# A change to a kernel

A Trainium2 kernel in Tile. Each change is traced through the code before it is run; then its result is given, and at the end why.

## The inputs

The reference program's inputs, by name, type and shape:

~~~text
L0_attn_a_x: float32 [4, 1024, 256]
L0_attn_a_kernel: float32 [3, 16, 256, 64]
L0_attn_a_WO: float32 [1, 1024, 256]
L0_attn_b_w_down_q: float32 [128, 256]
L0_attn_b_w_down_kv: float32 [128, 256]
L0_attn_b_w_up_q: float32 [1024, 128]
L0_attn_b_w_up_k: float32 [1024, 128]
L0_attn_b_w_up_v: float32 [1024, 128]
L0_attn_b_w_out: float32 [256, 1024]
L0_attn_b_ln_scale: float32 [256]
L0_attn_b_ln_bias: float32 [256]
L0_ffn_w1: float32 [256, 1024]
L0_ffn_b1: float32 [1024]
L0_ffn_w2: float32 [1024, 256]
L0_ffn_b2: float32 [256]
~~~

## The kernel

This version passes the check below. Lines that stand in the diff are not repeated here, as marked.

~~~python
from contextlib import ExitStack
import concourse.bass as bass
import concourse.tile as tile
from concourse import mybir
from concourse.bass import ts
from concourse.masks import make_identity
from concourse._compat import with_exitstack
F32 = mybir.dt.float32
AF = mybir.ActivationFunctionType
ALU = mybir.AluOpType
AX = mybir.AxisListType
PSUM = bass.MemoryType.PSUM
P = 128
B, S, D = 4, 1024, 256
H, DH = 16, 64
F = 1024
NC = D // P
NT = S // P
NF = F // P
QB = 512
NQB = S // QB
TQ = QB // P
SQ = 32
NG = P // SQ
HB = 2
NHB = NT // HB
LAG = 4
NK = 2 * NT + 1
POOL_DMA = 5
EPS = 1e-5
@with_exitstack
def hybrid_block_kernel(
    ctx: ExitStack,
    tc: tile.TileContext,
    x, wqkv_a, wo_a, wdq, wdkv, wuq, wuk, wuv, wo_b, ln_s, ln_b, w1, b1, w2, b2,
    rope_cos, rope_sin, out,
):
    nc = tc.nc
    ctx.enter_context(tc.manual_schedule())
    const = ctx.enter_context(tc.tile_pool(name="const", bufs=1))
# ... lines 41 to 46 stand in the diff
    for h in range(NQB):
        nc.sync.dma_start(xs[0][:, ts(h, TQ), :], xv[0, :, ts(h, TQ), :])
    ident = const.tile([P, P], F32, name="ident")
    make_identity(nc, ident)
    eps = const.tile([P, 1], F32, name="eps")
    nc.vector.memset(eps, EPS)
# ... lines 53 to 61 stand in the diff
    def scaling(name, blocks, again=False):
        where = {}
        for b, qb in blocks:
            for t in range(TQ):
                where[b, qb * TQ + t] = len(where)
        m = len(where)
        mv = const.tile([P, m, 2], F32, name=f"{name}_mv")
        rstd = const.tile([P, m], F32, name=f"{name}_rstd")
        shift = const.tile([P, m], F32, name=f"{name}_shift")
        more = const.tile([P, m], F32, name=f"{name}_more") if again else None
        def measure(b, t):
            stats = small.tile([P, 6], F32, tag="stats", name="stats")
            nc.vector.bn_stats(stats, xs[b][:, t, :])
            nc.vector.bn_aggr(mv[:, where[b, t], :], stats)
        def finish():
            nc.scalar.activation(rstd, mv[:, :, 1], AF.Sqrt, bias=eps)
            nc.vector.reciprocal(rstd, rstd)
            if again:
                nc.vector.tensor_mul(more, mv[:, :, 1], rstd)
                nc.vector.tensor_mul(more, more, rstd)
                nc.scalar.activation(more, more, AF.Sqrt, bias=eps)
                nc.vector.reciprocal(more, more)
            nc.vector.tensor_mul(shift, mv[:, :, 0], rstd)
            nc.vector.tensor_scalar_mul(shift, shift, -1.0)
        def get(b, t):
            i = slice(where[b, t], where[b, t] + 1)
            return shift[:, i], rstd[:, i], more[:, i] if again else None
        return measure, finish, {k: (lambda k=k: get(*k)) for k in where}
    def standardize(dst, src, shift, rstd):
        nc.scalar.activation(dst, src, AF.Identity, scale=rstd, bias=shift)
    def transposed(dst, src, c, affine=None):
        tr = ps_mm.tile([P, TQ, P], F32, tag="mm", name="tr")
        for t in range(TQ):
            nc.tensor.transpose(tr[:, t, :], src[:, t, ts(c, P)], ident)
        trf = tr.rearrange("p t q -> p (t q)")
        if affine is None:
            nc.scalar.copy(dst[:, c, :], trf)
        else:
            nc.scalar.activation(
                dst[:, c, :], trf, AF.Identity,
                scale=affine[0][:, c : c + 1], bias=affine[1][:, c : c + 1],
            )
    def paired(out, parts, first=True, last=True):
        for i, (lhsT, rhs) in enumerate(parts):
            for j in range(2):
                nc.tensor.matmul(
# ... lines 108 to 130 stand in the diff
            g, qs = steps[s]
            qT, kT = tiles[g]["qT"], tiles[g]["kT"]
            for j in range(2):
                sc[s, j] = ps_sc.tile([P, S], F32, tag="sc", name="sc")
            for m in range(S // 512):
                for j in range(2):
                    rows = slice(j * DH, (j + 1) * DH)
                    nc.tensor.matmul(
                        sc[s, j][:, ts(m, 512)], qT()[rows, ts(qs, P)], kT()[rows, ts(m, 512)],
                        start=True, stop=True,
                    )
        def exponentials(s, j):
            if j == 0:
                probs[s] = pp.tile([P, NK, NG, SQ], F32, tag="p", name="p")
                total[s] = small.tile([P, 2], F32, tag="total", name="total")
            nmax = small.tile([P, 1], F32, tag="nmax", name="nmax")
            nc.vector.tensor_reduce(nmax, sc[s, j], AX.X, ALU.max, negate=True)
            nc.scalar.activation(
                probs[s][:, ts(j, NT)].rearrange("p k c i -> p (k c i)"), sc.pop((s, j)), AF.Exp,
                bias=nmax, accum_out=total[s][:, j : j + 1],
            )
        def invert(s):
            t = total.pop(s)
            nc.vector.reciprocal(t, t)
            nc.scalar.copy(
                probs[s][:, 2 * NT].rearrange("p (j c) i -> p j (c i)", j=2),
                t.unsqueeze(2).to_broadcast([P, 2, DH]),
            )
# ... lines 159 to 165 stand in the diff
        squares = [(a, c) for a in range(NG) for c in range(NG)]
        def send(h, engine, which):
            if h not in pT:
                pT[h] = ptp.tile([P, NG, HB, NK, SQ], F32, tag="pT", name="pT")
            for a, c in which:
                engine.dma_start(pT[h][ts(c, SQ), a], T[h][ts(a, SQ), c])
        def weigh(h, part):
            v = tiles[HB * h // NT]["v"]()
            if part == 0:
                av[h] = ps_mm.tile([P, HB * P], F32, tag="mm", name="av")
            half = range(part * NT // 2, (part + 1) * NT // 2)
            paired(
                av[h], [(v[:, k], [pT[h][:, :, :, j * NT + k, :] for j in range(2)]) for k in half],
                first=(part == 0), last=(part == 1),
            )
            if part == 1:
                got = tmp.tile([P, HB * P], F32, tag="sums", name="sums")
                nc.scalar.copy(got, av.pop(h))
                oT[h] = otp.tile([P, HB * P], F32, tag="oT", name="oT")
                nc.gpsimd.tensor_tensor(
                    oT[h].rearrange("p (q a i) -> p a q i", a=NG, i=SQ),
                    got.rearrange("p (a q i) -> p a q i", a=NG, i=SQ),
                    pT.pop(h)[:, :, :, 2 * NT, :],
                    op=ALU.mult,
                )
        def project(h):
            g, t0 = divmod(HB * h, NT)
# ... lines 193 to 357 stand in the diff
                    nc.scalar.mul(dst, pq, scale_a)
                else:
                    nc.scalar.copy(dst, pq)
            def values(m):
                if m == 0:
                    made["v"] = vp.tile([P, NT, P], F32, tag="v", name="v")
                pv = ps_mm.tile([P, 2, P], F32, tag="mm", name="pv")
# ... lines 365 to 414 stand in the diff
            work = []
            for qb in range(NQB):
# ... lines 417 to 436 stand in the diff
                work += [(10 * qb + t, lambda t=t, f=first: f(t)) for t in range(TQ)]
                work += [(10 * qb + t + 2, lambda t=t, f=second: f(t)) for t in range(TQ)]
                work += [(10 * qb + 7 + 2 * c, lambda c=c, f=turned: f(c)) for c in range(NC)]
                work += [(3 * NT + 1 - 2 * i, lambda i=i, f=down: f(i)) for i in range(2)]
# ... lines 441 to 449 stand in the diff
            def rotate(i, qb):
                name, cols = ("qT", "kT")[i], ts(qb, QB)
                if qb == 0:
                    made[name] = qkp.tile([P, S], F32, tag=name, name=name)
                straight, dst = made[i, qb], made[name][:, cols]
                nc.gpsimd.tensor_mul(dst, straight, cos_sb[:, cols])
                nc.gpsimd.tensor_mul(straight, straight, sin_sb[:, cols])
                for r in range(2):
                    nc.gpsimd.dma_start(dst[r::2], straight[1 - r :: 2], accum_op=ALU.add)
            def values(qb):
                if qb == 0:
                    made["v"] = vp.tile([P, NT, P], F32, tag="v", name="v")
# ... lines 462 to 468 stand in the diff
                for qb in range(NQB):
                    k = 3 - 4 * i + 2 * qb
# ... lines 471 to 479 stand in the diff
    inv_freq = 1.0 / base ** (np.arange(0, DH, 2, dtype=np.float32) / DH)
    freqs = np.outer(np.arange(S, dtype=np.float32), inv_freq)
    cos = np.concatenate([np.cos(freqs), np.cos(freqs)], -1)[:, ::2]
    sin = np.concatenate([np.sin(freqs), np.sin(freqs)], -1)[:, ::2]
    cos = np.repeat(cos.T, 2, axis=0)
    sin = np.repeat(sin.T, 2, axis=0)
    sin[1::2] *= -1.0
    return cos.astype(np.float32), sin.astype(np.float32)
def kernel(**inputs):
    import numpy as np
    import concourse.bacc as bacc
    from concourse.bass_utils import run_bass_kernel_spmd
    given = {k: np.asarray(v) for k, v in inputs.items()}
    a, b, f = "L0_attn_a_", "L0_attn_b_", "L0_ffn_"
    cos, sin = _rope_tables()
    laid = {
        "x": given[a + "x"].reshape(B * S, D),
        "wqkv_a": given[a + "kernel"].transpose(0, 2, 1, 3).reshape(3, D, F),
        "wo_a": given[a + "WO"][0].reshape(DH, H, D).transpose(1, 0, 2).reshape(F, D),
        "wdq": given[b + "w_down_q"].T,
        "wdkv": given[b + "w_down_kv"].T,
        "wuq": given[b + "w_up_q"].T,
        "wuk": given[b + "w_up_k"].T,
        "wuv": given[b + "w_up_v"].T,
        "wo_b": given[b + "w_out"].T,
        "ln_s": given[b + "ln_scale"],
        "ln_b": given[b + "ln_bias"],
        "w1": given[f + "w1"],
        "b1": given[f + "b1"],
        "w2": given[f + "w2"],
        "b2": given[f + "b2"],
        "rope_cos": cos,
        "rope_sin": sin,
    }
    nc = bacc.Bacc("TRN2", target_bir_lowering=False, num_devices=1)
    arrays, args = {}, []
    for name, v in laid.items():
        arrays[f"in_{name}"] = v = np.ascontiguousarray(v)
        args.append(
            nc.dram_tensor(f"in_{name}", v.shape, mybir.dt.from_np(v.dtype), kind="ExternalInput").ap()
        )
    args.append(nc.dram_tensor("out_0", (B * S, D), F32, kind="ExternalOutput").ap())
    with tile.TileContext(nc) as tc:
        hybrid_block_kernel(tc, *args)
    r = run_bass_kernel_spmd(nc, [arrays], core_ids=[0])
    return r.results[0]["out_0"].reshape(B, S, D)
~~~

## The check

Each version is built for the chip and then run in the instruction-level simulator with its race detector on. The run must end, and the outputs must be finite and agree with the reference within bounds. A version can fail by a data race, a semaphore race, a deadlock, NaN or inf, wrong values, a read of memory that it has not written, or a refusal by the build. The simulator fills memory that was never written with NaN and refuses most reads of bytes that still belong to an earlier tile. Tile gives a tile its slot at its first write; tiles of one tag take their slots in the order in which the code first writes them, while other ready work may be reordered; a deadlock over slots is found when the kernel is built.

## Change 1, to the kernel above

~~~diff
--- before.py
+++ after.py
@@ -41,6 +41,10 @@
     small = ctx.enter_context(tc.tile_pool(name="small", bufs=6))
     ps_sc = ctx.enter_context(tc.tile_pool(name="ps_sc", bufs=3, space=PSUM))
     ps_mm = ctx.enter_context(tc.tile_pool(name="ps_mm", bufs=2, space=PSUM))
+    pool = lambda name, bufs: ctx.enter_context(tc.tile_pool(name=name, bufs=bufs))
+    pp, tp, ptp, otp, tmp = pool("p", 2), pool("T", 2), pool("pT", 2), pool("oT", 1), pool("tmp", 1)
+    lowp, highp, xnp, rp = pool("low", 2), pool("high", 2), pool("xn", 1), pool("rope", 2)
+    qkp, vp, wp, wop = pool("qk", 2), pool("v", 2), pool("wp", 2), pool("wo", 2)
     xv = x.rearrange("(b t p) d -> b p t d", p=P, t=NT)
     ov = out.rearrange("(b t p) d -> b p t d", p=P, t=NT)
     xs = [const.tile([P, NT, D], F32, tag=f"x{b}", name=f"x{b}") for b in range(B)]
@@ -53,9 +57,23 @@
     b1_sb = const.tile([P, NF], F32, name="b1_sb")
     lns_sb = const.tile([P, NC], F32, name="lns_sb")
     lnb_sb = const.tile([P, NC], F32, name="lnb_sb")
+    w1_sb = const.tile([P, NC, F], F32, name="w1_sb")
+    w2_sb = const.tile([P, NF, D], F32, name="w2_sb")
+    b2_sb = const.tile([P, D], F32, name="b2_sb")
+    wd_sb = const.tile([P, 2, NC, P], F32, name="wd_sb")
+    cos_sb = const.tile([P, S], F32, name="cos_sb")
+    sin_sb = const.tile([P, S], F32, name="sin_sb")
     def load_rest():
         for b in range(1, B):
             nc.sync.dma_start(xs[b], xv[b])
+        nc.gpsimd.dma_start(w1_sb, w1.rearrange("(c p) f -> p c f", p=P))
+        nc.gpsimd.dma_start(w2_sb, w2.rearrange("(c p) d -> p c d", p=P))
+        nc.gpsimd.dma_start(b2_sb, b2.partition_broadcast(P))
+        for i, w in enumerate((wdq, wdkv)):
+            nc.gpsimd.dma_start(wd_sb[:, i], w.rearrange("(c p) r -> p c r", p=P))
+        for j in range(2):
+            nc.gpsimd.dma_start(cos_sb[j * DH : (j + 1) * DH, :], rope_cos)
+            nc.gpsimd.dma_start(sin_sb[j * DH : (j + 1) * DH, :], rope_sin)
         nc.gpsimd.dma_start(b1_sb, b1.rearrange("(c p) -> p c", p=P))
         nc.gpsimd.dma_start(lns_sb, ln_s.rearrange("(c p) -> p c", p=P))
         nc.gpsimd.dma_start(lnb_sb, ln_b.rearrange("(c p) -> p c", p=P))
@@ -108,23 +126,26 @@
                     out[ts(j, DH)], lhsT[:, ts(j, DH)], rhs[j],
                     start=(first and i == 0), stop=(last and i == len(parts) - 1),
                 )
-    def attention(prep_batch, prep_pair, wo_sb, stack, others=()):
-        pool = lambda name, bufs: stack.enter_context(tc.tile_pool(name=name, bufs=bufs))
-        pp, tp, ptp, otp, tmp = pool("p", 2), pool("T", 2), pool("pT", 2), pool("oT", 2), pool("tmp", 1)
+    def attention(prep_batch, prep_pair, wo):
         pairs = [(b, pr) for b in range(B) for pr in range(NF)]
         steps = [(g, qs) for g in range(len(pairs)) for qs in range(NT)]
         n = len(steps)
-        pieces = {}
-        for k, f in others:
-            pieces.setdefault(k, []).append(f)
-        tiles = {}
+        pieces, first = {}, []
+        tiles, wos = {}, {}
+        def load_out(g):
+            wos[g] = wop.tile([P, D], F32, tag="wo", name="wo")
+            nc.gpsimd.dma_start(wos[g], wo[ts(pairs[g][1], P), :])
         for g, (b, pr) in enumerate(pairs):
-            if pr == 0:
-                for k, f in prep_batch(b):
-                    pieces.setdefault(NT * g - 4 * NT + k if g else -2, []).append(f)
-            tiles[g], work = prep_pair(b, pr)
+            for k, f in prep_batch(b) if pr == 0 else ():
+                first.append(f) if g == 0 else pieces.setdefault(NT * g - 4 * NT + k, []).append(f)
+            tiles[g], load, work = prep_pair(b, pr)
+            if g < 2:
+                first.insert(g, load)
+            else:
+                pieces.setdefault(NT * g - NT - 4, []).append(load)
+            pieces.setdefault(NT * g - 1, []).append(lambda g=g: load_out(g))
             for k, f in work:
-                pieces.setdefault(NT * g - NT + k if g else -2, []).append(f)
+                first.append(f) if g == 0 else pieces.setdefault(NT * g - NT + k, []).append(f)
         av = {}
         sc, probs, total, T, pT, oT = {}, {}, {}, {}, {}, {}
         def scores(s):
@@ -159,7 +180,9 @@
         def turn(s):
             h, q = divmod(s, HB)
             if q == 0:
-                T[h] = tp.tile([P, NG, HB, NK, SQ], F32, tag="T", name="T")
+                T[h] = tp.tile([P, NG * HB * NK * SQ], F32, tag="T", name="T").rearrange(
+                    "p (c q k i) -> p c q k i", c=NG, q=HB, k=NK
+                )
             nc.vector.transpose(
                 T[h][:, :, q, :, :].rearrange("p c k i -> p k c i"), probs.pop(s)
             )
@@ -193,165 +216,183 @@
             b, pr = pairs[g]
             po = ps_mm.tile([P, HB, D], F32, tag="mm", name="po")
             for t in range(HB):
-                paired(po[:, t, :], [(oT[h][:, ts(t, P)], [wo_sb[:, pr, :]] * 2)])
+                paired(po[:, t, :], [(oT[h][:, ts(t, P)], [wos[g]] * 2)])
             oT.pop(h)
             got = tmp.tile([P, HB, D], F32, tag="tmp", name="got")
             nc.scalar.copy(got, po)
             xd = xs[b][:, t0 : t0 + HB, :]
             nc.gpsimd.tensor_add(xd, xd, got)
-        for s in range(-2, n + LAG + 1):
-            h, part = divmod(s - LAG, HB)
-            ahead = 0 <= s + 1 < n
-            if 0 <= s < n:
-                invert(s)
-            if ahead:
-                scores(s + 1)
-                exponentials(s + 1, 0)
-            if part == 0 and 0 <= s // HB - 1 < n // HB:
-                send(s // HB - 1, nc.gpsimd, squares[len(squares) - POOL_DMA :])
-                T.pop(s // HB - 1)
-            if part == 0 and 0 <= h - 1 < n // HB:
-                project(h - 1)
-            if 0 <= h < n // HB:
-                weigh(h, part)
-            if ahead:
-                exponentials(s + 1, 1)
-            if 0 <= s < n:
-                turn(s)
-            if part == 1 and 0 <= s < n:
-                send(s // HB, nc.sync, squares[: len(squares) - POOL_DMA])
-            for f in pieces.get(s, ()):
-                f()
-    def ffn(store, behind=None):
-        with tc.tile_pool(name="fw", bufs=1) as fw, tc.tile_pool(name="fx", bufs=2) as fx, \
-                tc.tile_pool(name="fh", bufs=2) as fh, tc.tile_pool(name="fg", bufs=2) as fg:
-            w1_sb = fw.tile([P, NC, F], F32, name="w1_sb")
-            w2_sb = fw.tile([P, NF, D], F32, name="w2_sb")
-            b2_sb = fw.tile([P, D], F32, name="b2_sb")
-            nc.gpsimd.dma_start(b2_sb, b2.partition_broadcast(P))
-            nc.gpsimd.dma_start(w1_sb, w1.rearrange("(c p) f -> p c f", p=P))
-            nc.gpsimd.dma_start(w2_sb, w2.rearrange("(c p) d -> p c d", p=P))
-            blocks = [(b, qb) for b in range(B) for qb in range(NQB)]
-            factors = {}
-            def measure(which):
-                m = len(which) * TQ
-                stats = fw.tile([P, m, 6], F32, name=f"stats{which[0]}")
-                mv = fw.tile([P, m, 2], F32, name=f"mv{which[0]}")
-                rstd = fw.tile([P, m], F32, name=f"rstd{which[0]}")
-                for i, n in enumerate(which):
-                    b, qb = blocks[n]
+        def steps_with(others):
+            for k, f in others:
+                pieces.setdefault(k, []).append(f)
+            for s in range(-1, n + LAG + 1):
+                h, part = divmod(s - LAG, HB)
+                ahead = 0 <= s + 1 < n
+                if 0 <= s < n:
+                    invert(s)
+                if ahead:
+                    scores(s + 1)
+                    exponentials(s + 1, 0)
+                if part == 0 and 0 <= s // HB - 1 < n // HB:
+                    send(s // HB - 1, nc.gpsimd, squares[len(squares) - POOL_DMA :])
+                    T.pop(s // HB - 1)
+                if part == 0 and 0 <= h - 1 < n // HB:
+                    project(h - 1)
+                if 0 <= h < n // HB:
+                    weigh(h, part)
+                if ahead:
+                    exponentials(s + 1, 1)
+                if 0 <= s < n:
+                    turn(s)
+                if part == 1 and 0 <= s < n:
+                    send(s // HB, nc.sync, squares[: len(squares) - POOL_DMA])
+                for f in pieces.get(s, ()):
+                    f()
+        return first, steps_with
+    blocks = [(b, qb) for b in range(B) for qb in range(NQB)]
+    class Rows:
+        def __init__(self, name, sets, again=False):
+            self.finish, self.get, self.by = [], {}, {}
+            for i, which in enumerate(sets):
+                measure, finish, get = scaling(f"{name}{i}", which, again)
+                self.finish.append(finish)
+                self.get.update(get)
+                self.by.update({k: measure for k in get})
+        def measure(self, n, t):
+            b, t = blocks[n][0], blocks[n][1] * TQ + t
+            self.by[b, t](b, t)
+        def factors(self, n, t):
+            return self.get[blocks[n][0], blocks[n][1] * TQ + t]()
+    def ffn(rows, store):
+        xn, hT, gT, po = {}, {}, {}, {}
+        def normed(n):
+            b, qb = blocks[n]
+            xn[n] = xnp.tile([P, TQ, D], F32, tag="xn", name="xn")
+            for t in range(TQ):
+                xt = xs[b][:, qb * TQ + t, :]
+                standardize(xn[n][:, t, :], xt, *rows.factors(n, t)[:2])
+                nc.gpsimd.tensor_add(xt, xt, b2_sb)
+        def turned(n):
+            hT[n] = lowp.tile([P, NC, QB], F32, tag="low", name="hT")
+            for c in range(NC):
+                transposed(hT[n], xn[n], c)
+        def up(n, f):
+            if f == 0:
+                gT[n] = tp.tile([P, NG * HB * NK * SQ], F32, tag="T", name="gT")[
+                    :, : NF * QB
+                ].rearrange("p (f q) -> p f q", f=NF)
+            ph = ps_sc.tile([P, QB], F32, tag="sc", name="ph")
+            for c in range(NC):
+                nc.tensor.matmul(
+                    ph, w1_sb[:, c, ts(f, P)], hT[n][:, c, :],
+                    start=(c == 0), stop=(c == NC - 1),
+                )
+            nc.scalar.activation(gT[n][:, f, :], ph, AF.Gelu, bias=b1_sb[:, f : f + 1])
+        def down(n, t):
+            b, qb = blocks[n]
+            if t % 2 == 0:
+                po[n] = ps_mm.tile([P, 2, D], F32, tag="mm", name="po")
+            for f in range(NF):
+                nc.tensor.matmul(
+                    po[n][:, t % 2, :], gT[n][:, f, ts(t, P)], w2_sb[:, f, :],
+                    start=(f == 0), stop=(f == NF - 1),
+                )
+            if t % 2:
+                t0 = qb * TQ + t - 1
+                xd = xs[b][:, t0 : t0 + 2, :]
+                nc.vector.tensor_add(xd, xd, po[n])
+                if store:
+                    nc.sync.dma_start(ov[b, :, t0 : t0 + 2, :], xd)
+        return normed, turned, up, down
+    def ffn_between(rows, store, n_steps, nxt=None, prologue=(), ramp=None):
+        normed, turned, up, down = ffn(rows, store)
+        prologue = list(prologue)
+        n = n_steps
+        ends = [(n - 20 + i, lambda i=i: rows.measure(i // TQ, i % TQ)) for i in range(2 * TQ)]
+        ends += [(n - 2, lambda: rows.finish[0]()), (n - 2, lambda: normed(0)), (n - 1, lambda: turned(0))]
+        ends += [(n - 1 + (0, 0, 0, 1, 2, 2, 3, 3)[f], lambda f=f: up(0, f)) for f in range(NF)]
+        ends += [(n, lambda: normed(1))]
+        ends += [(n + 1, lambda m=m, t=t: rows.measure(m, t)) for m in range(2, 6) for t in range(TQ)]
+        ends += [(n + 2, lambda: rows.finish[1]()), (n + 3, lambda: turned(1)), (n + 4, lambda: down(0, 0))]
+        def rest():
+            for t in range(1, TQ):
+                down(0, t)
+            for m in range(1, len(blocks)):
+                for f in range(NF):
+                    up(m, f)
+                    if f == 1 and m + 1 < len(blocks):
+                        normed(m + 1)
+                    if f == 2 and m == 1:
+                        for i in range(2 * TQ):
+                            rows.measure(6 + i // TQ, i % TQ)
+                    if f == 3 and nxt:
+                        for t in range(TQ):
+                            nxt.measure(m - 1, t) if m <= 6 else None
+                    if f == 4 and m == 3:
+                        rows.finish[2]()
+                        if nxt:
+                            nxt.finish[0]()
+                    if m >= 4 and prologue:
+                        prologue.pop(0)()
+                if m + 1 < len(blocks):
+                    turned(m + 1)
                     for t in range(TQ):
-                        nc.vector.bn_stats(stats[:, i * TQ + t, :], xs[b][:, qb * TQ + t, :])
-                        nc.vector.bn_aggr(mv[:, i * TQ + t, :], stats[:, i * TQ + t, :])
-                    factors[n] = mv[:, ts(i, TQ), :], rstd[:, ts(i, TQ)]
-                def finish():
-                    nc.scalar.activation(rstd, mv[:, :, 1], AF.Sqrt, bias=eps)
-                    nc.vector.reciprocal(rstd, rstd)
-                return finish
-            def normed(n):
-                b, qb = blocks[n]
-                xb = xs[b][:, ts(qb, TQ), :]
-                xn = fx.tile([P, TQ, D], F32, tag="xn", name="xn")
-                mv, rstd = factors[n]
+                        down(m, t)
+            while prologue:
+                prologue.pop(0)()
+            if nxt:
+                nxt.finish[1]()
+            else:
                 for t in range(TQ):
-                    nc.vector.tensor_scalar(
-                        xn[:, t, :], xb[:, t, :], mv[:, t, 0:1], rstd[:, t : t + 1],
-                        op0=ALU.subtract, op1=ALU.mult,
-                    )
-                    nc.gpsimd.tensor_add(xb[:, t, :], xb[:, t, :], b2_sb)
-                return xn
-            def turned(xn):
-                hT = fh.tile([P, NC, QB], F32, tag="hT", name="hT")
-                for c in range(NC):
-                    transposed(hT, xn, c)
-                return hT
-            measure([0])()
-            xn = normed(0)
-            second = measure([1])
-            hT = turned(xn)
-            second()
-            rest = None
-            for n, (b, qb) in enumerate(blocks):
-                more = n + 1 < len(blocks)
-                if more:
-                    xn = normed(n + 1)
-                if n == 0:
-                    rest = measure(list(range(2, len(blocks))))
-                gT = fg.tile([P, NF, QB], F32, tag="gT", name="gT")
-                for f in range(NF):
-                    ph = ps_sc.tile([P, QB], F32, tag="sc", name="ph")
-                    for c in range(NC):
-                        nc.tensor.matmul(
-                            ph, w1_sb[:, c, ts(f, P)], hT[:, c, :],
-                            start=(c == 0), stop=(c == NC - 1),
-                        )
-                    nc.scalar.activation(gT[:, f, :], ph, AF.Gelu, bias=b1_sb[:, f : f + 1])
-                if n == 0:
-                    rest()
-                if behind:
-                    behind(n)
-                if more:
-                    hT = turned(xn)
-                for t2 in range(TQ // 2):
-                    po = ps_mm.tile([P, 2, D], F32, tag="mm", name="po")
-                    for t in range(2):
-                        for f in range(NF):
-                            nc.tensor.matmul(
-                                po[:, t, :], gT[:, f, ts(2 * t2 + t, P)], w2_sb[:, f, :],
-                                start=(f == 0), stop=(f == NF - 1),
-                            )
-                    t0 = qb * TQ + 2 * t2
-                    xd = xs[b][:, t0 : t0 + 2, :]
-                    nc.vector.tensor_add(xd, xd, po)
-                    if store:
-                        nc.sync.dma_start(ov[b, :, t0 : t0 + 2, :], xd)
-    with ExitStack() as st:
-        pool = lambda name, bufs: st.enter_context(tc.tile_pool(name=name, bufs=bufs))
-        wa, hp, xp, qkp, vp = pool("wa", 1), pool("ha", 2), pool("xa", 1), pool("qk", 2), pool("v", 2)
-        wqkv_sb = wa.tile([P, 3, NC, F], F32, name="wqkv_sb")
-        wo_sb = wa.tile([P, NF, D], F32, name="wo_sb")
-        for i in (1, 0, 2):
-            nc.gpsimd.dma_start(wqkv_sb[:, i], wqkv_a[i].rearrange("(c p) f -> p c f", p=P))
-        nc.gpsimd.dma_start(wo_sb, wo_a.rearrange("(c p) d -> p c d", p=P))
-        load_rest()
+                    down(len(blocks) - 1, t)
+        last = [(t - 1, lambda t=t: down(len(blocks) - 1, t)) for t in range(TQ)]
+        if nxt:
+            last += [
+                (12 + 2 * i, lambda i=i: nxt.measure(6 + i // TQ, i % TQ)) for i in range(2 * TQ)
+            ] + [(30, lambda: nxt.finish[2]())]
+        return ends, rest, last
+    def layer_a():
         scale_a = 1.0 / (DH * DH * H)
         hTs = {}
-        rows = {}
-        blocks = [(b, qb) for b in range(B) for qb in range(NQB)]
-        for name, which in (("a0", blocks[:1]), ("a1", blocks[1:2]), ("a2", blocks[2:])):
-            measure, finish, got = scaling(name, which)
-            rows.update(got)
-            if name != "a2":
-                for b, qb in which:
-                    for t in range(TQ):
-                        measure(b, qb * TQ + t)
-                finish()
-        later = [(4 + i, lambda k=k: measure(*k)) for i, k in enumerate(got)]
-        later += [(4 + len(got), finish)]
+        rows = Rows("a", (blocks[:1], blocks[1:2], blocks[2:]))
         def batch_a(b):
             work = []
             for qb in range(NQB):
                 k = {}
                 def straight(t, b=b, k=k, qb=qb):
+                    if t == 0 and b == 0:
+                        for i in range(TQ):
+                            rows.measure(qb, i)
+                        rows.finish[qb]()
                     if t == 0:
-                        k["xn"] = xp.tile([P, TQ, D], F32, tag="xn", name="xn")
-                    standardize(k["xn"][:, t, :], xs[b][:, qb * TQ + t, :], *rows[b, qb * TQ + t]()[:2])
+                        k["xn"] = xnp.tile([P, TQ, D], F32, tag="xn", name="xn")
+                    standardize(
+                        k["xn"][:, t, :], xs[b][:, qb * TQ + t, :],
+                        *rows.factors(NQB * b + qb, t)[:2],
+                    )
                 def turned(c, b=b, k=k, qb=qb):
                     if c == 0:
-                        hTs[b, qb] = hp.tile([P, NC, QB], F32, tag=f"hT{qb}", name=f"hT{qb}")
+                        p, tag = ((lowp, "low"), (highp, "high"))[qb]
+                        hTs[b, qb] = p.tile([P, NC, QB], F32, tag=tag, name="hT")
                     transposed(hTs[b, qb], k["xn"], c)
                 work += [(10 * qb + t, lambda t=t, f=straight: f(t)) for t in range(TQ)]
                 work += [(10 * qb + 5 + 2 * c, lambda c=c, f=turned: f(c)) for c in range(NC)]
             return work
         def pair_a(b, pr):
             made = {}
+            def load():
+                w = made["w"] = wp.tile([P, 3, NC, P], F32, tag="w", name="w")
+                for i in (1, 0, 2):
+                    nc.gpsimd.dma_start(
+                        w[:, i], wqkv_a[i, :, ts(pr, P)].rearrange("(c p) f -> p c f", p=P)
+                    )
             def qk(i, qb):
                 name = ("qT", "kT")[i]
                 if qb == 0:
                     made[name] = qkp.tile([P, S], F32, tag=name, name=name)
                 pq = ps_mm.tile([P, QB], F32, tag="mm", name="pq")
                 paired(pq, [
-                    (wqkv_sb[:, i, c, ts(pr, P)], [hTs[b, qb][:, c, :]] * 2) for c in range(NC)
+                    (made["w"][:, i, c, :], [hTs[b, qb][:, c, :]] * 2) for c in range(NC)
                 ])
                 dst = made[name][:, ts(qb, QB)]
                 if i == 0:
@@ -365,50 +406,18 @@
                 for t in range(2):
                     qb, tt = divmod(2 * m + t, TQ)
                     paired(pv[:, t, :], [
-                        (hTs[b, qb][:, c, ts(tt, P)], [wqkv_sb[:, 2, c, ts(pr, P)]] * 2)
+                        (hTs[b, qb][:, c, ts(tt, P)], [made["w"][:, 2, c, :]] * 2)
                         for c in range(NC)
                     ])
                 nc.scalar.copy(made["v"][:, ts(m, 2), :], pv)
             work = [(5 - 4 * i + 2 * qb, lambda i=i, qb=qb: qk(i, qb)) for i in (1, 0) for qb in range(NQB)]
             work += [(5 + 2 * m, lambda m=m: values(m)) for m in range(NT // 2)]
-            return {name: lambda name=name: made[name] for name in ("qT", "kT", "v")}, work
-        attention(batch_a, pair_a, wo_sb, st, later)
-    blocks = [(b, qb) for b in range(B) for qb in range(NQB)]
-    rows_b, finish_b = {}, []
-    measure_b = {}
-    for name, which in (("b0", blocks[:-1]), ("b1", blocks[-1:])):
-        measure, finish, got = scaling(name, which, again=True)
-        rows_b.update(got)
-        finish_b.append(finish)
-        measure_b.update({k: measure for k in got})
-    def behind(n):
-        if n:
-            b, qb = blocks[n - 1]
-            for t in range(TQ):
-                measure_b[b, qb * TQ + t](b, qb * TQ + t)
-        if n == len(blocks) - 1:
-            finish_b[0]()
-    ffn(store=False, behind=behind)
-    for t in range(TQ):
-        measure_b[B - 1, NT - TQ + t](B - 1, NT - TQ + t)
-    finish_b[1]()
-    with ExitStack() as st:
-        pool = lambda name, bufs: st.enter_context(tc.tile_pool(name=name, bufs=bufs))
-        wb, hp, xp, rp = pool("wb", 1), pool("hb", 2), pool("xb", 1), pool("rope", 3)
-        cp, qkp, vp = pool("cb", 1), pool("qk", 2), pool("v", 2)
-        wd_sb = wb.tile([P, 2, NC, P], F32, name="wd_sb")
-        wu_sb = wb.tile([P, 3, F], F32, name="wu_sb")
-        wo_sb = wb.tile([P, NF, D], F32, name="wo_sb")
-        cos_sb = wb.tile([P, S], F32, name="cos_sb")
-        sin_sb = wb.tile([P, S], F32, name="sin_sb")
-        for i, w in enumerate((wdq, wdkv)):
-            nc.sync.dma_start(wd_sb[:, i], w.rearrange("(c p) r -> p c r", p=P))
-        for i, w in enumerate((wuq, wuk, wuv)):
-            nc.sync.dma_start(wu_sb[:, i, :], w)
-        for j in range(2):
-            nc.sync.dma_start(cos_sb[j * DH : (j + 1) * DH, :], rope_cos)
-            nc.sync.dma_start(sin_sb[j * DH : (j + 1) * DH, :], rope_sin)
-        nc.sync.dma_start(wo_sb, wo_b.rearrange("(c p) d -> p c d", p=P))
+            return {name: lambda name=name: made[name] for name in ("qT", "kT", "v")}, load, work
+        later = [(4 + i, lambda i=i: rows.measure(2 + i // TQ, i % TQ)) for i in range(6 * TQ)]
+        later += [(4 + 6 * TQ, lambda: rows.finish[2]())]
+        first, steps = attention(batch_a, pair_a, wo_a)
+        return first, lambda others: steps(later + others)
+    def layer_b(rows):
         scale_b = 1.0 / 8.0
         cs = {}
         def batch_b(b):
@@ -417,20 +426,22 @@
                 k = {}
                 def first(t, b=b, k=k, qb=qb):
                     if t == 0:
-                        k["x1"] = xp.tile([P, TQ, D], F32, tag="x1", name="x1")
+                        k["x1"] = xnp.tile([P, TQ, D], F32, tag="xn", name="x1")
                     xt = xs[b][:, qb * TQ + t, :]
-                    standardize(k["x1"][:, t, :], xt, *rows_b[b, qb * TQ + t]()[:2])
+                    standardize(k["x1"][:, t, :], xt, *rows.factors(NQB * b + qb, t)[:2])
                     nc.gpsimd.tensor_add(xt, xt, k["x1"][:, t, :])
                 def second(t, b=b, k=k, qb=qb):
                     x1 = k["x1"][:, t, :]
-                    nc.scalar.mul(x1, x1, rows_b[b, qb * TQ + t]()[2])
+                    nc.scalar.mul(x1, x1, rows.factors(NQB * b + qb, t)[2])
                 def turned(c, k=k):
                     if c == 0:
-                        k["hT"] = hp.tile([P, NC, QB], F32, tag="hT", name="hT")
+                        k["hT"] = lowp.tile([P, NC, QB], F32, tag="low", name="hT")
                     transposed(k["hT"], k["x1"], c, affine=(lns_sb, lnb_sb))
                 def down(i, k=k, qb=qb):
                     if qb == 0:
-                        cs[b, i] = cp.tile([P, S], F32, tag=f"c{i}", name=f"c{i}")
+                        cs[b, i] = highp.tile([P, NC, QB], F32, tag="high", name=f"c{i}").rearrange(
+                            "p c q -> p (c q)"
+                        )
                     pc = ps_mm.tile([P, QB], F32, tag="mm", name="pc")
                     paired(pc, [(wd_sb[:, i, c, :], [k["hT"][:, c, :]] * 2) for c in range(NC)])
                     nc.scalar.copy(cs[b, i][:, ts(qb, QB)], pc)
@@ -441,9 +452,13 @@
             return work
         def pair_b(b, pr):
             made = {}
+            def load():
+                w = made["w"] = wp.tile([P, 3, NC, P], F32, tag="w", name="w")[:, :, 0, :]
+                for i, up in enumerate((wuq, wuk, wuv)):
+                    nc.gpsimd.dma_start(w[:, i], up[:, ts(pr, P)])
             def qk(i, qb):
                 pq = ps_mm.tile([P, QB], F32, tag="mm", name="pq")
-                paired(pq, [(wu_sb[:, i, ts(pr, P)], [cs[b, i][:, ts(qb, QB)]] * 2)])
+                paired(pq, [(made["w"][:, i, :], [cs[b, i][:, ts(qb, QB)]] * 2)])
                 straight = rp.tile([P, QB], F32, tag="straight", name="straight")
                 made[i, qb] = straight
                 nc.scalar.mul(straight, pq, (scale_b, 1.0)[i])
@@ -462,7 +477,7 @@
                 pv = ps_mm.tile([P, TQ, P], F32, tag="mm", name="pv")
                 for t in range(TQ):
                     lhsT = cs[b, 1][:, ts(qb * TQ + t, P)]
-                    paired(pv[:, t, :], [(lhsT, [wu_sb[:, 2, ts(pr, P)]] * 2)])
+                    paired(pv[:, t, :], [(lhsT, [made["w"][:, 2, :]] * 2)])
                 nc.scalar.copy(made["v"][:, ts(qb, TQ), :], pv)
             work = []
             for i in (1, 0):
@@ -471,9 +486,24 @@
                     work += [(k, lambda i=i, qb=qb: qk(i, qb))]
                     work += [(k + 1, lambda i=i, qb=qb: rotate(i, qb))]
             work += [(5 + 2 * qb, lambda qb=qb: values(qb)) for qb in range(NQB)]
-            return {name: lambda name=name: made[name] for name in ("qT", "kT", "v")}, work
-        attention(batch_b, pair_b, wo_sb, st)
-    ffn(store=True)
+            return {name: lambda name=name: made[name] for name in ("qT", "kT", "v")}, load, work
+        return attention(batch_b, pair_b, wo_b)
+    n_steps = B * NF * NT
+    sets = (blocks[:2], blocks[2:6], blocks[6:])
+    first_a, steps_a = layer_a()
+    rows_b = Rows("b", sets, again=True)
+    first_b, steps_b = layer_b(rows_b)
+    end_a, rest_a, ramp_b = ffn_between(Rows("f", sets), False, n_steps, rows_b, first_b)
+    end_b, rest_b, _ = ffn_between(Rows("g", sets), True, n_steps)
+    for f in first_a[:2]:
+        f()
+    load_rest()
+    for f in first_a[2:]:
+        f()
+    steps_a(end_a)
+    rest_a()
+    steps_b(ramp_b + end_b)
+    rest_b()
 def _rope_tables():
     import numpy as np
     base = 10000.0
~~~

### Trace

1. Hunks in order.
- Pools become global: `pp, tp, ptp` with 2 buffers, `otp` 1, `tmp` 1, `lowp, highp` 2, `xnp` 1, `rp` 2, `qkp, vp, wp, wop` 2.
- `w1_sb`, `w2_sb`, `b2_sb`, `wd_sb`, `cos_sb`, `sin_sb` move to `const`, loaded in `load_rest`.
- `attention` returns `first, steps_with`; weights come per pair through tags "w" and "wo".
- `turn` makes T a flat 4352-element tile with a view.
- `ffn` is split into `normed, turned, up, down`; gT shares tag "T", hT shares "low", xn shares "xn".
- `ffn_between` spreads the FFN over the ends of both attention layers and runs layer b's `prologue` inside `rest`.
- Layers a and b use `Rows`; b's x1 takes tag "xn", its hT "low", its c0 and c1 "high".

2. Space, in bytes per partition. Const: x 32768, w1 and w2 16384, b2 1024, wd 2048, cos and sin 8192, ident 512, eps, b1, lns and lnb 128 after 32-byte padding. Row factors: a 576, b 640, f 512, g 512. This makes 63296. Small: 6 × 96 = 576. Others: p 17408, T 34816, pT 34816, oT 1024, tmp 3072, low 8192, high 8192, xn 4096, rope 4096, qk 16384, v 8192, w 6144, wo 2048, together 148480. The total is 212352 against about 208 KiB, the usable size that the Trainium skill's SBUF page gives. It fits by about 500 bytes. PSUM: "sc" 3 × 2 banks plus "mm" 2 banks is 8.

3. Are the pair weights present before use? `first.insert(g, load)` puts loads 0 and 1 at the front. For g=2 the load runs at s=4 and the work starts at s=9 in a, s=7 in b. w(g) is loaded at 8g−12, and w(g−2) is last read by `values` at 8g−13 in a, at 8g−17 in b. `load_out(g)` runs at 8g−1; `project` reads wos[g] from 8g+6 to 8g+12, and `load_out(g+2)` comes at 8g+15. The smallest key is −1 (b's `qk(1,0)` for g=1), and the loop starts at −1. Closed.

4. Is x final when measured? `ends` measures blocks 0 and 1 (batch 0) from s=236, long after pair 7. Blocks 2 to 5 come at n+1. Blocks 6 and 7 come in `rest` at m=1, after `project(127)` at s=260. `nxt.measure(m - 1, t)` runs after `down(m-1, ·)`. `nxt.finish[0]` at m=3 follows measures at m=1 and 2, and prologue pops start at m=4. `down(7,t)` ends at s=2 and the measures of blocks 6 and 7 start at s=12. The data order holds.

5. gT in tag "T" at the first handover. `up(0,0)` at s=255 wants the slot of T[126]; its last DMAs were emitted at s=254 by `send(126, nc.gpsimd, ...)`. NF·QB = 4096 fits in 4352. Then gT[1] takes T[127], whose last send is at s=256. Closed.

6. The handover back to layer b. T[0] is first written at s=0 and takes gT[6]'s slot, free after m=6. T[1] is first written by `turn(2)` at s=2 and takes gT[7]'s. `last` has `(t - 1, ... down(len(blocks) - 1, t))`, so `down(7,3)` runs in the pieces of s=2, after `turn(2)` in code. The new tile's first write therefore stands before the old tile's last read. Can this clear by itself? Only if PE runs ahead of VectorE: the matmuls of `down(7,3)` need nothing from `turn(2)`, so with each engine in its own order it clears. In one strict order it would not. Left open.

7. Tag "xn", one buffer, inside `rest` of layer a. The prologue is load, load, `first`×4, `second`×4, `turned`×2, `down`×2, then the same twelve for qb=1, then 10 pair items: 36. Pop j falls at m = 4 + j//8, f = j%8.
- m=4, f=1: `normed(m + 1)` writes xn[5] into the only slot.
- m=4, f=2: pop 2 is `first(0)`, with `k["x1"] = xnp.tile([P, TQ, D], F32, tag="xn", name="x1")` and a `standardize` that writes it.
- End of m=4: `turned(m + 1)` is the reader of xn[5].
So x1's first write stands five `up` calls before the last reads of the tile whose slot it needs.

8. Can engines clear it in code order? The x1 write is a ScalarE activation, and the Trainium skill's tensor engine page says ScalarE is strict FIFO. It must wait for the transposes of xn[5]. On PE these follow `up(4,3)` to `up(4,7)`. Each `up` takes a "sc" slot that only its Gelu on ScalarE empties, and those Gelus stand behind the x1 write. The three slots take f=3, 4 and 5; `up(4,6)` cannot start. PE then never reaches `turned(5)`, and ScalarE never passes x1. That is a cycle.

9. Would reordering break it? If the scheduler held x1 back and issued the later Gelus and `turned(5)` first, x1 would follow. Nothing in tag "mm" or "low" forbids this: turned(5)'s tr tiles precede those of the prologue. The next crossings are alike: `normed(6)` at m=5 f=1 precedes the prologue's `turned` at f=2 and 3; `first` for qb=1 at m=5 f=6 precedes `turned(6)`; `normed(7)` at m=6 f=1 precedes `turned` at f=6 and 7. Each resolves only by moving work past the blocked write on the same engine.

The kernel enters `tc.manual_schedule()`, which by its name keeps the written order. Its body is not printed, so this is the remaining doubt. The loop of the passing version fits a kept order: with one buffer, qb=0's `turned` at 7 and 9 precedes qb=1's `first` at 10.

10. Remaining places. "low" alternates hT[4], hT[5], the prologue's hT, hT[6]; each predecessor's last read is emitted before the new first write. "high": cs[1,1] at s=55 follows pair 7's `values` at s=55, appended earlier. oT with one buffer: written at 2h+5, read by `project(h)` at 2h+6, next write at 2h+7. "straight" with two: each `rotate` precedes the third `qk`. po[7] spans s=−1 to 0 with one other "mm" tile, and two fit. Operands are legal: GpSimd touches only SBUF tiles, and PSUM is read by ScalarE and VectorE.

11. Weighing. Values, data order and space close, the last narrowly. The fault met first is the single "xn" slot shared by `normed(m + 1)` and the prologue at m=4: a cycle between the x1 write and the Gelus behind it, certain if code order is kept. The T[1] crossing in step 6 is a lesser one. The forecast is a slot deadlock found at the build; a pass remains possible if the scheduler moves ready work past the blocked write.

Verdict before the run: it deadlocks (chance of passing: 33 in 100).

### Result

The version deadlocked.

~~~text
DeadlockException: Deadlock detected!
Tile x1_13708 (needed by I-13709, InstActivation from kernel.py::109) is waiting for a slot of tag 'xn' of pool 'xn' (bufs=1); all of that tag's slots are held by xn_13691.
Tile ph_13741 (needed by I-13742, InstMatmult from kernel.py::286) is waiting for a slot of tag 'sc' of pool 'ps_sc' (bufs=3); all of that tag's slots are held by ph_13711, ph_13729, ph_13735.
If the tiles on a line above must be live at the same time, raise bufs= for their tag or give some of them another tag.
  line 552, in kernel: with tile.TileContext(nc) as tc:
~~~

## Trying a fix

Steps 7 and 8 found this fault: `xn_13691` is the normed block that `turned(5)` still has to read, `x1_13708` is the prologue's tile behind it, and the three held `ph` slots of tag 'sc' are what stops `ph_13741`. The `T[1]` crossing of step 6 is mended too.

~~~diff
--- before.py
+++ after.py
@@ -321,5 +321,5 @@
                 for f in range(NF):
                     up(m, f)
-                    if f == 1 and m + 1 < len(blocks):
+                    if f == (1 if m < 4 else NF - 1) and m + 1 < len(blocks):
                         normed(m + 1)
                     if f == 2 and m == 1:
@@ -333,6 +333,7 @@
                         if nxt:
                             nxt.finish[0]()
-                    if m >= 4 and prologue:
-                        prologue.pop(0)()
+                    for _ in range(2 if m >= 4 and f < NF - 1 else 0):
+                        if prologue:
+                            prologue.pop(0)()
                 if m + 1 < len(blocks):
                     turned(m + 1)
@@ -346,5 +347,5 @@
                 for t in range(TQ):
                     down(len(blocks) - 1, t)
-        last = [(t - 1, lambda t=t: down(len(blocks) - 1, t)) for t in range(TQ)]
+        last = [(max(t - 2, -1), lambda t=t: down(len(blocks) - 1, t)) for t in range(TQ)]
         if nxt:
             last += [
~~~

Fourteen pops at m=4 hold two loads and the twelve items of qb=0; fourteen at m=5 hold the twelve of qb=1 and two pair items. Each x1 and its hT then end before `normed(m + 1)` and `turned(m + 1)`, so "xn" and "low" close. `down(7,3)` moves to s=1, before `turn(2)`. No space is added. The remaining risk is a later fault that the deadlock hid; a pass is more likely than not. Chance of passing: 80 in 100.

The patched version passed the check.

The run confirms the three hunks together, on the simulator and not on a chip. The patch cures the fault for the check by keeping the two users of "xn" apart. It gives up the early `normed(m + 1)` from m=4 on, in the last FFN too, where no prologue needs that. The `last` hunk was not tested alone, so its need is unproven. The printed lines show no further place to mend.

## Why change 1 failed

The deciding rule comes from the message and the code: with bufs=1, a tile whose first write precedes in code the old tile's last reads cannot get the slot unless those reads run first. Here the reads wait on the engine that holds the write.

In the kernel before the change, x1 had its own pool `xb`, and the FFN's xn had pool `fx` with two buffers, closed before layer b began.

On a chip. The build stops while the instructions are being ordered, so no program exists and nothing reaches a chip.

The trace in hindsight. Steps 7 and 8 decided it. Recounted, two statements are too wide. Step 7's place for pop j holds up to j=31; in the failing version the last four pops run in `while prologue`. Step 9 says that each later crossing resolves only by moving work past the blocked write. That holds for `normed(6)` and `normed(7)`, because `second` calls on the old x1 stand behind them on ScalarE. It is false for `first` of qb=1: on PE only `up(5,7)` stands before the transposes of `turned(6)`, and "sc" and "mm" have slots for them whose old readers precede the write, so PE could finish those reads in its own order.

Step 9 rested on a guess, that `tc.manual_schedule()` "by its name keeps the written order". The result settles that ready ScalarE work was not moved past the blocked write here, while PE did run on past it as far as `up(4,5)`.

Step 6's open doubt was T[1] wanting gT[7]'s slot before `down(7,3)`: the patched version has that call before `turn(2)`. By the code, PE could clear the old order too, since nothing before `down(7,3)` on PE waits for `turn(2)`. The further "xn" crossings of step 9 were not reached in the failing run, and the patched version removes them with the hunks that pace the pops and delay `normed(m + 1)`. The patch adds no tile, so the space sum of step 2, 212352 bytes, holds for the patched version, which fits.

To carry over. When a change interleaves two phases that share a tag, list the tag's first writes in code order and check that each first write stands after the last read of the tile whose slot it takes. Where it does not, follow whether that read waits, directly or through another tag such as "sc", for work that stands behind the write on the write's engine.
